# A change to a kernel

A Trainium2 kernel in raw Bass. Each change is traced through the code before it is run; then its result is given, and at the end why.

## The inputs

The reference program's inputs, by name, type and shape:

~~~text
r_bottom_output: float32 [2048, 128]
ids: int32 [2048, 26]
tbl_0: float32 [1250, 128]
tbl_1: float32 [12500, 128]
tbl_2: float32 [1250, 128]
tbl_3: float32 [12500, 128]
tbl_4: float32 [125000, 128]
tbl_5: float32 [1250, 128]
tbl_6: float32 [1000, 128]
tbl_7: float32 [1250, 128]
tbl_8: float32 [12500, 128]
tbl_9: float32 [1250, 128]
tbl_10: float32 [12500, 128]
tbl_11: float32 [12500, 128]
tbl_12: float32 [1250, 128]
tbl_13: float32 [12500, 128]
tbl_14: float32 [1000, 128]
tbl_15: float32 [12500, 128]
tbl_16: float32 [12500, 128]
tbl_17: float32 [1000, 128]
tbl_18: float32 [1250, 128]
tbl_19: float32 [1250, 128]
tbl_20: float32 [1000, 128]
tbl_21: float32 [1000, 128]
tbl_22: float32 [1250, 128]
tbl_23: float32 [1250, 128]
tbl_24: float32 [1250, 128]
tbl_25: float32 [1250, 128]
W_top1: float32 [479, 512]
b_top1: float32 [512]
W_top2: float32 [512, 256]
b_top2: float32 [256]
W_top3: float32 [256, 1]
~~~

## The kernel

This version passes the check below. Lines that stand in the diff are not repeated here, as marked.

~~~python
import concourse.bass as bass
from concourse import mybir
from contextlib import ExitStack
P = 128
BATCH = 2048
TILES = BATCH // P
D = 128
TABLES = 26
SLOTS = TABLES + 1
PAD = 32
GRP = P // 4
NG = SLOTS - 1
N1, N2 = 512, 256
C1 = N1 // P
PAIRS = SLOTS * (SLOTS - 1) // 2
HALF = SLOTS // 2
CHUNKS = [min(P, PAIRS - P * c) for c in range(-(-PAIRS // P))]
ROUND = 4
GROUPS_PER_STEP = 8
GRAM_STEPS = GRP // GROUPS_PER_STEP
ROWS = 3 * PAD + SLOTS
PAIR = 2 * P
PARTS = 3
def pair_row(f, g):
    return f * SLOTS - f * (f + 1) // 2 + g - f - 1
def w1_pieces():
    runs = [(NG * (HALF - r) - HALF + r, NG - r, pair_row(r, r + 1)) for r in range(HALF + 1)]
    runs += [(NG * (HALF - r) - HALF, r, pair_row(NG - r, NG - r + 1)) for r in range(1, HALF)]
    pieces = []
    for at, count, row in runs:
        while count:
            inside = min(count, P - at % P)
            pieces.append((at // P, at % P, inside, row))
            at, count, row = at + inside, count - inside, row + inside
    return pieces
def rounds_of(slots):
    runs = []
    for k in slots:
        if runs and runs[-1][-1] == k - 1 and len(runs[-1]) < ROUND:
            runs[-1].append(k)
        else:
            runs.append([k])
    rounds = []
    for run in runs:
        if rounds and sum(map(len, rounds[-1])) + len(run) <= ROUND:
            rounds[-1].append(run)
        else:
            rounds.append([run])
    return rounds
def build(nc, bottom, ids, tables, w1, b1, w2, b2, w3, out):
    fp32, bf16, fp16, i16 = mybir.dt.float32, mybir.dt.bfloat16, mybir.dt.float16, mybir.dt.int16
    ALU = mybir.AluOpType
    ACT = mybir.ActivationFunctionType
    hot_rows = min(tbl.shape[0] for tbl in tables)
    hot = [f for f in range(TABLES) if tables[f].shape[0] == hot_rows]
    HOT = len(hot)
    HC = -(-hot_rows // P)
    HP = hot_rows // HC
    assert HC * HP == hot_rows and hot_rows <= 2048
    hot_slots = rounds_of([1 + f for f in hot])
    rounds = rounds_of([k for k in range(SLOTS) if k - 1 not in hot])
    ROUNDS = len(rounds)
    COLUMNS = SLOTS - HOT
# ... lines 64 to 69 stand in the diff
        def sb(name, shape, dt=fp32):
            return ctx.enter_context(nc.sbuf_tensor(name, shape, dt))
        def ps(name, shape, dt=fp32):
            return ctx.enter_context(nc.psum_tensor(name, shape, dt))
        def sem(name):
            return ctx.enter_context(nc.semaphore(name))
        ident = sb("ident", [P, P])
        ident_bf = sb("ident_bf", [P, P], bf16)
        ident_fp16 = sb("ident_fp16", [P, P], fp16)
        ids_all = sb("ids_all", [P, TILES, TABLES], mybir.dt.int32)
        ids_hot = sb("ids_hot", [P, HOT, TILES], fp16)
        ids_wide = sb("ids_wide", [P, HOT, BATCH], fp16)
# ... lines 82 to 88 stand in the diff
        X = [sb(f"X{s}", [P, COLUMNS, D]) for s in range(2)]
        XT = [sb(f"XT{s}", [P, P, PAD]) for s in range(2)]
        gram_sb = sb("gram_sb", [P, NG, GRP])
        Z = sb("Z", [P, NG, PAD])
        folded = sb("folded", [P, HALF + 1, NG])
        fill_mask = sb("fill_mask", [P, HALF - 1, HALF - 1])
        ZT = sb("ZT", [P, len(CHUNKS), P])
        bottomT = [sb(f"bottomT{s}", [P, P]) for s in range(2)]
        XT16 = [x[:].rearrange("d p f -> d (p f)").bitcast(i16).rearrange("d (p c) -> d p c", p=P) for x in XT]
        w1_sb = sb("w1_sb", [P, len(CHUNKS) + 1, N1])
        w2_sb = sb("w2_sb", [P, C1, N2])
# ... lines 100 to 106 stand in the diff
        ysum = sb("ysum", [P, 1])
        y = sb("y", [P, TILES])
# ... lines 109 to 116 stand in the diff
        mask_ones = sem("mask_ones")
        mask_ready = sem("mask_ready")
        folded_high = sem("folded_high")
        folded_all = sem("folded_all")
        bottomt_moved = sem("bottomt_moved")
        ident_zero = sem("ident_zero")
        ident_ready = sem("ident_ready")
        pads_zero = sem("pads_zero")
        w1_in = sem("w1_in")
        w2_in = sem("w2_in")
        vecs_in = sem("vecs_in")
        xt_full = [sem(f"xt_full{k}") for k in range(2)]
        xt_moved = [sem(f"xt_moved{k}") for k in range(2)]
        gram_full = sem("gram_full")
        gram_dve = sem("gram_dve")
        gram_act = sem("gram_act")
        z_ready = sem("z_ready")
        zt_full = sem("zt_full")
# ... lines 135 to 142 stand in the diff
        y_ready = sem("y_ready")
        y_out = sem("y_out")
        all_ids_in = sem("all_ids_in")
        ids_hot_ready = sem("ids_hot_ready")
        idents_cast = sem("idents_cast")
        rows_counted = sem("rows_counted")
        rows_wide = sem("rows_wide")
        tab_in = [sem(f"tab_in{u}") for u in range(HOT)]
        tab_cast = [sem(f"tab_cast{k}") for k in range(2)]
        tab_rest = sem("tab_rest")
        tab_last = sem("tab_last")
        wide_full = sem("wide_full")
        wide_moved = sem("wide_moved")
        onehot_ready = sem("onehot_ready")
        hot_full = sem("hot_full")
        hot_moved = sem("hot_moved")
        hot_steps = sem("hot_steps")
        hot_placed = sem("hot_placed")
        load_steps = sem("load_steps")
        gather_steps = sem("gather_steps")
        fold_steps = sem("fold_steps")
        block = ctx.enter_context(nc.Block())
        def slots_of(r):
            return [k for run in rounds[r] for k in run]
        def tables_of(r):
            return [k - 1 for k in slots_of(r) if k > 0]
        moves = [sum(len(rounds[r]) for r in range(k, ROUNDS, 2)) for k in range(2)]
        hot_moves, u0 = [], 0
        for rnd in hot_slots:
            for run in rnd:
                hot_moves.append((u0, run))
                u0 += len(run)
        def moves_before(r):
            return sum(len(rounds[q]) for q in range(r % 2, r, 2))
        def wait(eng, s, value):
            if not (isinstance(value, int) and value <= 0):
                eng.wait_ge(s, value)
        def pipeline(eng, step):
            last = TILES // 2 - 1
            step(0, 0, 0, False, True)
            step(1, 0, 1, True, True)
            with eng.Fori(1, last) as n:
                step(2 * n, n, 0, True, True)
                step(2 * n + 1, n, 1, True, True)
# ... lines 187 to 195 stand in the diff
        def _(sp):
            def load_tile(t, s):
                wait(sp, xt_full[1], per_bank[1] * (t - 1))
                sp.sem_inc(load_steps, 1)
                sp.dma_start(idx[s][:], ids_v[:, t, :]).then_inc(ids_in[s], 16)
                sp.dma_start(X[s][:, 0, :], bottom_v[:, t, :]).then_inc(bottom_in[s], 16)
            load_tile(0, 0)
            sp.dma_start(ids_all[:], ids_v).then_inc(all_ids_in, 16)
            for u, f in enumerate(hot):
                sp.dma_start(tab[u], tables[f].rearrange("(p c) d -> p (c d)", p=HP)).then_inc(tab_in[u], 16)
            load_tile(1, 1)
# ... lines 207 to 214 stand in the diff
                load_tile(2 * n, 0)
                load_tile(2 * n + 1, 1)
            sp.wait_ge(y_ready, TILES)
            sp.dma_start(out.rearrange("(p t) o -> p (t o)", t=TILES), y[:]).then_inc(y_out, 16)
            sp.wait_ge(y_out, 16)
        w1_loads = 1 + len(w1_pieces())
        @block.gpsimd
        def _(pool):
            def gather(t, n, s):
                pool.wait_ge(ids_in[s], 16 * (n + 1))
                wait(pool, xt_full[1], per_bank[1] * (t - 1))
                pool.sem_inc(gather_steps, 1)
                for r in range(ROUNDS):
                    for f in tables_of(r):
                        column = first_column[r] + slots_of(r).index(1 + f)
                        pool.indirect_dma_start(X[s][:, column, :], None, tables[f],
                                                bass.IndirectOffsetOnAxis(idx[s][:, f:f + 1], 0)
                                                ).then_inc(gathered[s][r], 16)
            pool.memset(ident[:], 0.0).then_inc(ident_zero, 1)
            pool.wait_ge(ident_zero, 1)
            pool.affine_select(out=ident[:], in_=ident[:], compare_op=ALU.not_equal, fill=1.0, base=0,
                               pattern=[[-1, P]], channel_multiplier=1).then_inc(ident_ready, 1)
            pool.memset(fill_mask[:], 1.0).then_inc(mask_ones, 1)
            pool.wait_ge(mask_ones, 1)
            pool.affine_select(out=fill_mask[:], in_=fill_mask[:], compare_op=ALU.is_ge, fill=0.0,
                               base=HALF - 2, pattern=[[-1, HALF - 1], [-1, HALF - 1]], channel_multiplier=0).then_inc(mask_ready, 1)
            pool.iota(row_number[:], pattern=[[1, HC]], base=0, channel_multiplier=HC,
                      allow_small_or_imprecise_dtypes=True).then_inc(rows_counted, 1)
            gather(0, 0, 0)
            gather(1, 0, 1)
            with pool.Fori(1, TILES // 2) as n:
                gather(2 * n, n, 0)
                gather(2 * n + 1, n, 1)
        @block.tensor
        def _(pe):
            def spread_ids(k_from, k_to):
                for k in range(k_from, k_to):
                    u, four = k % HOT, k // HOT
                    wait(pe, wide_moved, k - 3)
                    for j in range(4):
                        t = 4 * four + j
                        mm = pe.matmul(spread_banks[k % 4][:, P * j:P * (j + 1)],
                                       ids_hot[:, u, t:t + 1].to_broadcast([P, P]), ident_fp16[:],
                                       start=True, stop=True)
                    mm.then_inc(wide_full, 1)
            def lookup(m, u, part_from, part_to):
                if part_from == 0:
                    pe.wait_ge(onehot_ready, HOT * m + u + 1)
                    wait(pe, hot_moved, HOT * m + u)
# ... lines 264 to 270 stand in the diff
                half = PARTS * HC // 2
                lookup(m, j // 2, half * (j % 2), half * (j % 2 + 1))
            def transposes(t, n, s, r):
                k = r % 2
                if r == 0:
                    pe.wait_ge(bottom_in[s], 16 * (n + 1))
                pe.wait_ge(gathered[s][r], 16 * len(tables_of(r)) * (n + 1))
                wait(pe, xt_moved[k], moves[k] * t + moves_before(r))
                for j in range(len(slots_of(r))):
                    halves = X[s][:, first_column[r] + j, :].bitcast(bf16).rearrange("p (d h) -> p h d", h=2)
                    for h in range(2):
                        mm = pe.transpose(xt_ps[k][:, 2 * j + h, :], halves[:, h, :], ident_bf[:])
                mm.then_inc(xt_full[k], 1)
            def gram(t, s, r):
                if r == 0:
# ... lines 286 to 351 stand in the diff
                gram(t, s, 2)
# ... lines 353 to 358 stand in the diff
            pe.wait_ge(pads_zero, 3)
            spread_ids(0, HOT)
            for u in range(HOT):
                pe.wait_ge(tab_cast[0], u + 1)
# ... lines 363 to 380 stand in the diff
                dst = XT16[s][:, :, 2 * run[0]:2 * (run[0] + m)].rearrange("d (grp q) c -> d c q grp", q=4)
# ... lines 382 to 402 stand in the diff
                dve.wait_ge(z_ready, t + 1)
                wait(dve, zt_full, t)
                dve.tensor_copy(folded[:], Z[:, :, HALF::-1].rearrange("p g f -> p f g")).then_inc(folded_high, 1)
                dve.wait_ge(folded_high, t + 1)
                dve.sem_inc(fold_steps, 1)
                first = PAD * (HALF - 1) + HALF + 1 + PAD + 1
                low = Z[:].rearrange("p g f -> p (g f)")[:, first:first + (PAD + 1) * (HALF - 1)]
                dve.copy_predicated(folded[:, 1:HALF, 0:HALF - 1], fill_mask[:].bitcast(mybir.dt.int32),
                                    low.rearrange("p (r c) -> p r c", c=PAD + 1)[:, :, 0:HALF - 1]
# ... lines 412 to 434 stand in the diff
                                         accum_out=ysum[:]).then_inc(prod_done, 1)
                dve.wait_ge(prod_done, t + 1)
                dve.tensor_copy(y[:, bass.ds(t, 1)], ysum[:]).then_inc(y_ready, 1)
# ... lines 438 to 459 stand in the diff
            dve.memset(t_ps[:], 0.0).then_inc(pads_zero, 1)
# ... lines 461 to 472 stand in the diff
                dve.tensor_tensor(tab[u], tab[u], tab_parts[:, u, 0, :], ALU.subtract).then_inc(tab_rest, 1)
            after_part0(0)
            for u in range(HOT):
                if u + 1 < HOT:
                    after_part0(u + 1)
# ... lines 478 to 484 stand in the diff
            move_zt(TILES - 1)
            layer3(TILES - 1)
        @block.scalar
        def _(act):
# ... lines 489 to 542 stand in the diff
                act.wait_ge(tab_in[u], 16)
                act.copy(tab_parts[:, u, 0, :], tab[u]).then_inc(tab_cast[0], 1)
            def keep_spread(k):
                act.wait_ge(wide_full, k + 1)
                u, four = k % HOT, k // HOT
                act.copy(ids_wide[:, u, 4 * P * four:4 * P * (four + 1)], spread_banks[k % 4]
                         ).then_inc(wide_moved, 1)
            part0(0)
            part0(1)
            keep_spread(0)
            for u in range(HOT):
                act.wait_ge(tab_rest, u + 1)
                act.copy(tab_parts[:, u, 1, :], tab[u]).then_inc(tab_cast[1], 1)
                if u + 2 < HOT:
                    part0(u + 2)
                if u + 1 < HOT:
# ... lines 559 to 570 stand in the diff
    import numpy as _np
    import concourse.bacc as _bacc
    from concourse import mybir as _mybir
    from concourse.bass_utils import run_bass_kernel_spmd as _run
    nc = _bacc.Bacc("TRN2", target_bir_lowering=False, num_devices=1)
    arrays, dram = {}, {}
    for name in _INS:
        a = _np.ascontiguousarray(inputs[name])
        arrays[f"in_{name}_dram"] = a
        dram[name] = nc.dram_tensor(f"in_{name}_dram", a.shape, _mybir.dt.from_np(a.dtype),
                                    kind="ExternalInput").ap()
    out = nc.dram_tensor("out_0_dram", (BATCH, 1), _mybir.dt.float32, kind="ExternalOutput").ap()
    build(nc, dram["r_bottom_output"], dram["ids"], [dram[f"tbl_{f}"] for f in range(TABLES)],
          dram["W_top1"], dram["b_top1"], dram["W_top2"], dram["b_top2"], dram["W_top3"], out)
    r = _run(nc, [arrays], core_ids=[0])
    return r.results[0]["out_0_dram"]
~~~

## The check

Each version is built for the chip and then run in the instruction-level simulator with its race detector on. The run must end, and the outputs must be finite and agree with the reference within bounds. A version can fail by a data race, a semaphore race, a deadlock, NaN or inf, wrong values, a read of memory that it has not written, or a refusal by the build. The simulator fills memory that was never written with NaN and refuses most reads of bytes that still belong to an earlier tile. The race detector takes semaphore waits and drains, with what follows from them, as order. Queue order serves between TensorE's matmuls and transposes, except in the row-tile case below; on another engine it does not order a compute instruction's write after an earlier compute instruction's read, whatever the distance. It also counts as data races, when nothing orders them, two engines on one PSUM bank and 32-partition quadrant, reads included; two matmuls from different row tiles of one tiling mode into one bank and quadrant; and two Pool instructions in which different Q7 cores both read or both write the same 16 partitions, the cores being counted from each operand's start partition. A wait on an engine's compute instruction covers its earlier compute instructions. Most reads of SBUF or PSUM bytes last written under another tensor's name are refused, padding included.

## Change 1, to the kernel above

~~~diff
--- before.py
+++ after.py
@@ -64,6 +64,8 @@
     per_bank = ((ROUNDS + 1) // 2, ROUNDS // 2)
     first_column = [sum(len(run) for rnd in rounds[:r] for run in rnd) for r in range(ROUNDS)]
     hot_buffer = [u % 2 if u < HOT - 1 or HOT % 2 == 0 else 2 for u in range(HOT)]
+    hot_buffers = max(hot_buffer) + 1
+    first_buffer = [u % hot_buffers for u in range(HOT)]
     bottom_v = bottom.rearrange("(p t) d -> p t d", t=TILES)
     ids_v = ids.rearrange("(p t) f -> p t f", t=TILES)
     with ExitStack() as ctx:
@@ -82,7 +84,7 @@
         row_number = sb("row_number", [P, HC], fp16)
         row_wide = sb("row_wide", [P, HC, PAIR], fp16)
         tab_parts = sb("tab_parts", [HP, HOT, PARTS, HC * D], bf16)
-        onehot = [sb(f"onehot{k}", [HP, HC, PAIR], bf16) for k in range(max(hot_buffer) + 1)]
+        onehot = [sb(f"onehot{k}", [HP, HC, PAIR], bf16) for k in range(hot_buffers)]
         hotT = sb("hotT", [P, HOT, BATCH])
         tab = [hotT[0:HP, u, BATCH - HC * D:BATCH] for u in range(HOT)]
         idx = [sb(f"idx{s}", [P, TABLES], mybir.dt.int32) for s in range(2)]
@@ -100,7 +102,6 @@
         b1_sb = sb("b1_sb", [P, C1])
         b2_sb = sb("b2_sb", [P, N2])
         w3_sb = sb("w3_sb", [P, N2])
-        h1 = sb("h1", [P, N1])
         h1T = sb("h1T", [P, C1, P])
         h2 = sb("h2", [P, N2])
         prod = sb("prod", [P, N2])
@@ -109,8 +110,9 @@
         xt_ps = [ps(f"xt_ps{k}", [P, 2 * ROUND, P], bf16) for k in range(2)]
         gram_ps = ps("gram_ps", [P, 2, 512])
         hot_ps = ps("hot_ps", [P, PAIR])
-        t_ps = ps("t_ps", [P, C1, P])
-        h_ps = ps("h_ps", [P, N1])
+        t_ps = ps("t_ps", [P, len(CHUNKS), P])
+        h1_ps = ps("h1_ps", [P, C1, P])
+        h2_ps = ps("h2_ps", [P, 512])
         ids_in = [sem(f"ids_in{s}") for s in range(2)]
         bottom_in = [sem(f"bottom_in{s}") for s in range(2)]
         gathered = [[sem(f"gathered{s}_{r}") for r in range(ROUNDS)] for s in range(2)]
@@ -135,8 +137,6 @@
         zt_moved = sem("zt_moved")
         h1_full = sem("h1_full")
         h1_moved = sem("h1_moved")
-        h1t_full = sem("h1t_full")
-        h1t_moved = sem("h1t_moved")
         h2_full = sem("h2_full")
         h2_moved = sem("h2_moved")
         prod_done = sem("prod_done")
@@ -187,9 +187,11 @@
             step(2 * last, last, 0, True, False)
             step(2 * last + 1, last, 1, True, False)
         SPREADS = HOT * TILES // 4
-        spread_banks = [gram_ps[:, 0, :], gram_ps[:, 1, :], t_ps[:].rearrange("p c n -> p (c n)"), h_ps[:]]
+        spread_banks = [gram_ps[:, 0, :], gram_ps[:, 1, :], h1_ps[:].rearrange("p c n -> p (c n)"), h2_ps[:]]
         def spreads(u):
             return HOT + u * (SPREADS - HOT) // HOT
+        def buffer_of(m, u):
+            return onehot[(first_buffer if isinstance(m, int) and m == 0 else hot_buffer)[u]]
         def late_lookup(t, s):
             return s == 0 and not (isinstance(t, int) and t == 0)
         @block.sync
@@ -207,8 +209,8 @@
             for c, row, count, w_row in w1_pieces():
                 sp.dma_start(w1_sb[row:row + count, c, :], w1[w_row:w_row + count, :]).then_inc(w1_in, 16)
             sp.dma_start(w1_sb[:, len(CHUNKS), :], w1[PAIRS:PAIRS + D, :]).then_inc(w1_in, 16)
-            sp.dma_start(w2_sb[:], w2.rearrange("(p c) n -> p c n", c=C1)).then_inc(w2_in, 16)
-            sp.dma_start(b1_sb[:], b1.rearrange("(p c) -> p c", c=C1)).then_inc(vecs_in, 16)
+            sp.dma_start(w2_sb[:], w2.rearrange("(c p) n -> p c n", c=C1)).then_inc(w2_in, 16)
+            sp.dma_start(b1_sb[:], b1.rearrange("(c p) -> p c", c=C1)).then_inc(vecs_in, 16)
             sp.dma_start(b2_sb[:], b2.rearrange("(o n) -> o n", o=1).to_broadcast([P, N2])).then_inc(vecs_in, 16)
             sp.dma_start(w3_sb[:], w3.rearrange("n o -> o n").to_broadcast([P, N2])).then_inc(vecs_in, 16)
             with sp.Fori(1, TILES // 2) as n:
@@ -264,7 +266,7 @@
                 for k in range(part_from, part_to):
                     part, c = k // HC, k % HC
                     mm = pe.matmul(hot_ps[:], tab_parts[:, u, part, D * c:D * (c + 1)],
-                                   onehot[hot_buffer[u]][:, c, :], start=(k == 0), stop=(k == PARTS * HC - 1))
+                                   buffer_of(m, u)[:, c, :], start=(k == 0), stop=(k == PARTS * HC - 1))
                 if part_to == PARTS * HC:
                     mm.then_inc(hot_full, 1)
             def lookup_segment(m, j):
@@ -286,66 +288,71 @@
                     pe.wait_ge(xt_moved[0], moves[0] * (t + 1))
                     pe.wait_ge(xt_moved[1], moves[1] * (t + 1))
                     pe.wait_ge(hot_placed, len(hot_moves) * (t + 1))
-                wait(pe, gram_dve, GRAM_STEPS * t + r)
-                wait(pe, gram_act, GRAM_STEPS * t + r)
-                for k in range(GROUPS_PER_STEP):
-                    grp = GROUPS_PER_STEP * r + k
-                    four = XT[s][:, 4 * grp:4 * (grp + 1), :]
-                    mm = pe.matmul(gram_ps[0:ROWS, k // 4, (k % 4) * 4 * NG:(k % 4 + 1) * 4 * NG],
-                                   four.rearrange("d q f -> d (q f)")[:, 0:ROWS], four[:, :, 1:SLOTS],
-                                   start=True, stop=True)
-                mm.then_inc(gram_full, 1)
+                for b in range(2):
+                    half = 2 * GRAM_STEPS * t + 2 * r + b
+                    wait(pe, gram_dve, half - 1)
+                    wait(pe, gram_act, half - 1)
+                    for k in range(GROUPS_PER_STEP // 2):
+                        grp = GROUPS_PER_STEP * r + GROUPS_PER_STEP // 2 * b + k
+                        four = XT[s][:, 4 * grp:4 * (grp + 1), :]
+                        mm = pe.matmul(gram_ps[0:ROWS, b, k * 4 * NG:(k + 1) * 4 * NG],
+                                       four.rearrange("d q f -> d (q f)")[:, 0:ROWS], four[:, :, 1:SLOTS],
+                                       start=True, stop=True)
+                    mm.then_inc(gram_full, 1)
             def z_transposes(t):
                 pe.wait_ge(folded_all, t + 1)
                 pairs = folded[:].rearrange("p r c -> p (r c)")[:, HALF:HALF + PAIRS]
                 for c, k in enumerate(CHUNKS):
                     mm = pe.transpose(t_ps[0:k, c, :], pairs[:, P * c:P * c + k], ident[:])
                 mm.then_inc(zt_full, 1)
-            def layer1(t, s):
-                pe.wait_ge(w1_in, 16 * w1_loads)
-                pe.wait_ge(bottomt_moved, t + 1)
-                pe.wait_ge(zt_moved, t + 1)
-                wait(pe, h2_moved, t)
-                for c, k in enumerate(CHUNKS):
-                    pe.matmul(h_ps[:], ZT[0:k, c, :], w1_sb[0:k, c, :], start=(c == 0), stop=False)
-                pe.matmul(h_ps[:], bottomT[s][:], w1_sb[:, len(CHUNKS), :], start=False,
-                          stop=True).then_inc(h1_full, 1)
-            def h1_transposes(t):
-                pe.wait_ge(h1_moved, t + 1)
-                chunks = h1[:].rearrange("b (p c) -> b c p", c=C1)
-                for c in range(C1):
-                    mm = pe.transpose(t_ps[:, c, :], chunks[:, c, :], ident[:])
-                mm.then_inc(h1t_full, 1)
+            def layer1(t, s, c_from, c_to):
+                if c_from == 0:
+                    pe.wait_ge(w1_in, 16 * w1_loads)
+                    pe.wait_ge(bottomt_moved, t + 1)
+                    pe.wait_ge(zt_moved, t + 1)
+                    wait(pe, h1_moved, C1 * t)
+                for c in range(c_from, c_to):
+                    outputs = slice(P * c, P * (c + 1))
+                    for j, k in enumerate(CHUNKS):
+                        pe.matmul(h1_ps[:, c, :], w1_sb[0:k, j, outputs], ZT[0:k, j, :], start=(j == 0), stop=False)
+                    pe.matmul(h1_ps[:, c, :], w1_sb[:, len(CHUNKS), outputs], bottomT[s][:], start=False,
+                              stop=True).then_inc(h1_full, 1)
             def layer2(t):
                 pe.wait_ge(w2_in, 16)
-                pe.wait_ge(h1t_moved, C1 * (t + 1))
+                wait(pe, h2_moved, t)
                 for c in range(C1):
-                    mm = pe.matmul(h_ps[:, 0:N2], h1T[:, c, :], w2_sb[:, c, :], start=(c == 0), stop=(c == C1 - 1))
+                    pe.wait_ge(h1_moved, C1 * t + c + 1)
+                    mm = pe.matmul(h2_ps[:, 0:N2], h1T[:, c, :], w2_sb[:, c, :], start=(c == 0), stop=(c == C1 - 1))
                 mm.then_inc(h2_full, 1)
             def step(t, n, s, mlp, lookups):
                 segments = iter(range(4) if s == 0 else range(4, 2 * HOT - 1))
+                last = s == 1 and not lookups
                 def segment():
                     if lookups:
                         lookup_segment(n + 1, next(segments))
-                transposes(t, n, s, 0)
-                transposes(t, n, s, 1)
+                first = isinstance(t, int) and t == 0
+                if not first:
+                    transposes(t, n, s, 0)
+                    transposes(t, n, s, 1)
                 if late_lookup(t, s):
                     lookup_segment(n, 2 * HOT - 1)
                 if s == 1:
                     segment()
-                transposes(t, n, s, 2)
-                transposes(t, n, s, 3)
                 if mlp:
                     z_transposes(t - 1)
-                transposes(t, n, s, 4)
-                transposes(t, n, s, 5)
+                if not first:
+                    transposes(t, n, s, 2)
+                    transposes(t, n, s, 3)
                 if mlp:
-                    layer1(t - 1, 1 - s)
+                    layer1(t - 1, 1 - s, 0, C1 // 2)
+                if not first:
+                    transposes(t, n, s, 4)
+                    transposes(t, n, s, 5)
+                if mlp:
+                    layer1(t - 1, 1 - s, C1 // 2, C1)
                 segment()
-                if mlp:
-                    h1_transposes(t - 1)
                 gram(t, s, 0)
-                if mlp:
+                if mlp and not last:
                     layer2(t - 1)
                 gram(t, s, 1)
                 segment()
@@ -353,6 +360,8 @@
                 segment()
                 gram(t, s, 3)
                 segment()
+                if last:
+                    layer2(t - 1)
             assert ROUNDS == 6 and GRAM_STEPS == 4 and HOT == 5
             pe.wait_ge(idents_cast, 2)
             pe.wait_ge(ids_hot_ready, HOT)
@@ -363,18 +372,21 @@
                 pe.wait_ge(tab_cast[1], u + 1)
                 pe.wait_ge(tab_last, u + 1)
                 lookup(0, u, 0, PARTS * HC)
+                if u < HOT - 1:
+                    transposes(0, 0, 0, u)
                 spread_ids(spreads(u), spreads(u + 1))
+            transposes(0, 0, 0, 4)
+            transposes(0, 0, 0, 5)
             pe.wait_ge(ident_ready, 1)
             pe.wait_ge(wide_moved, SPREADS)
             pipeline(pe, step)
             z_transposes(TILES - 1)
-            layer1(TILES - 1, 1)
-            h1_transposes(TILES - 1)
+            layer1(TILES - 1, 1, 0, C1)
             layer2(TILES - 1)
         def move_xt(eng, copy, t, n, s, r):
             k = r % 2
             eng.wait_ge(xt_full[k], per_bank[k] * t + r // 2 + 1)
-            wait(eng, gram_full, GRAM_STEPS * (t - 1))
+            wait(eng, gram_full, 2 * GRAM_STEPS * (t - 1))
             j = 0
             for run in rounds[r]:
                 m = len(run)
@@ -382,21 +394,23 @@
                 src = xt_ps[k][:, 2 * j:2 * (j + m), :].bitcast(i16).rearrange("d c (q grp) -> d c q grp", q=4)
                 copy(dst, src).then_inc(xt_moved[k], 1)
                 j += m
-        def move_gram(eng, copy, t, r, quadrants, done):
-            eng.wait_ge(gram_full, GRAM_STEPS * t + r + 1)
-            wait(eng, z_ready, t)
-            for q in quadrants:
-                rows = slice(PAD * q, PAD * (q + 1))
-                src = gram_ps[rows, :, 0:16 * NG].rearrange("p b (m n) -> p b m n", n=4 * NG)
-                dst = gram_sb[rows, :, GROUPS_PER_STEP * r:GROUPS_PER_STEP * (r + 1)]
-                last = copy(dst.rearrange("p g (b m) -> p b m g", b=2), src[:, :, :, NG * q:NG * (q + 1)])
-            last.then_inc(done, 1)
+        def move_gram(eng, copy, t, r, quadrants, done, fine):
+            for first, banks in ((0, 1), (1, 1)) if fine else ((0, 2),):
+                eng.wait_ge(gram_full, 2 * GRAM_STEPS * t + 2 * r + first + banks)
+                wait(eng, z_ready, t)
+                for q in quadrants:
+                    rows = slice(PAD * q, PAD * (q + 1))
+                    src = gram_ps[rows, first:first + banks, 0:16 * NG].rearrange("p b (m n) -> p b m n", n=4 * NG)
+                    group = GROUPS_PER_STEP * r + GROUPS_PER_STEP // 2 * first
+                    dst = gram_sb[rows, :, group:group + GROUPS_PER_STEP // 2 * banks]
+                    last = copy(dst.rearrange("p g (b m) -> p b m g", b=banks), src[:, :, :, NG * q:NG * (q + 1)])
+                last.then_inc(done, banks)
         @block.vector
         def _(dve):
             copy = nc.vector.tensor_copy
             def z_blocks(t):
-                dve.wait_ge(gram_dve, GRAM_STEPS * (t + 1))
-                dve.wait_ge(gram_act, GRAM_STEPS * (t + 1))
+                dve.wait_ge(gram_dve, 2 * GRAM_STEPS * (t + 1))
+                dve.wait_ge(gram_act, 2 * GRAM_STEPS * (t + 1))
                 wait(dve, folded_all, t)
                 dve.transpose(Z[:].rearrange("p g f -> p (g f)"),
                               gram_sb[:].rearrange("p g r -> p (g r)")).then_inc(z_ready, 1)
@@ -412,23 +426,28 @@
                                     ).then_inc(folded_all, 1)
             def one_hot(m, u):
                 wait(dve, wide_moved, u + 1 if isinstance(m, int) and m == 0 else SPREADS)
-                before = [v for v in range(u) if hot_buffer[v] == hot_buffer[u]]
-                if before:
-                    dve.wait_ge(hot_full, HOT * m + before[-1] + 1)
+                if isinstance(m, int) and m == 0:
+                    wait(dve, hot_full, u + 1 - hot_buffers)
+                elif u == 0 and isinstance(m, int) and m == 1:
+                    dve.wait_ge(hot_full, HOT)
                 else:
-                    last = max(v for v in range(HOT) if hot_buffer[v] == hot_buffer[u])
-                    wait(dve, hot_full, HOT * (m - 1) + last + 1)
+                    before = [v for v in range(u) if hot_buffer[v] == hot_buffer[u]]
+                    if before:
+                        dve.wait_ge(hot_full, HOT * m + before[-1] + 1)
+                    else:
+                        last = max(v for v in range(HOT) if hot_buffer[v] == hot_buffer[u])
+                        wait(dve, hot_full, HOT * (m - 1) + last + 1)
                 ids_of = ids_wide[0:HP, u:u + 1, bass.ds(PAIR * m, PAIR)]
-                dve.tensor_tensor(onehot[hot_buffer[u]][:], ids_of.to_broadcast([HP, HC, PAIR]),
+                dve.tensor_tensor(buffer_of(m, u)[:], ids_of.to_broadcast([HP, HC, PAIR]),
                                   row_wide[0:HP], ALU.is_equal).then_inc(onehot_ready, 1)
             def move_zt(t):
                 dve.wait_ge(zt_full, t + 1)
-                wait(dve, h1_full, t)
-                dve.tensor_copy(ZT[:], t_ps[:, 0:len(CHUNKS), :]).then_inc(zt_moved, 1)
+                wait(dve, h1_full, C1 * t)
+                dve.tensor_copy(ZT[:], t_ps[:]).then_inc(zt_moved, 1)
             def layer3(t):
                 dve.wait_ge(h2_full, t + 1)
                 wait(dve, prod_done, t)
-                dve.tensor_tensor(h2[:], h_ps[:, 0:N2], b2_sb[:], ALU.add).then_inc(h2_moved, 1)
+                dve.tensor_tensor(h2[:], h2_ps[:, 0:N2], b2_sb[:], ALU.add).then_inc(h2_moved, 1)
                 dve.wait_ge(h2_moved, t + 1)
                 wait(dve, y_ready, t)
                 dve.scalar_tensor_tensor(prod[:], h2[:], 0.0, w3_sb[:], ALU.max, ALU.mult,
@@ -438,22 +457,23 @@
             def step(t, n, s, mlp, lookups):
                 if lookups and s == 0:
                     one_hot(n + 1, 0)
-                move_xt(dve, copy, t, n, s, 2)
                 if mlp:
                     move_zt(t - 1)
-                move_xt(dve, copy, t, n, s, 4)
+                if not (isinstance(t, int) and t == 0):
+                    move_xt(dve, copy, t, n, s, 2)
+                    move_xt(dve, copy, t, n, s, 4)
                 if lookups:
                     one_hot(n + 1, (1, 3)[s])
-                move_gram(dve, copy, t, 0, (0, 1), gram_dve)
+                move_gram(dve, copy, t, 0, (0, 1), gram_dve, not lookups)
                 if mlp:
                     layer3(t - 1)
-                move_gram(dve, copy, t, 1, (0, 1), gram_dve)
+                move_gram(dve, copy, t, 1, (0, 1), gram_dve, not lookups)
                 if lookups and s == 1:
                     one_hot(n + 1, 4)
-                move_gram(dve, copy, t, 2, (0, 1), gram_dve)
+                move_gram(dve, copy, t, 2, (0, 1), gram_dve, not lookups)
                 if lookups and s == 0:
                     one_hot(n + 1, 2)
-                move_gram(dve, copy, t, 3, (0, 1), gram_dve)
+                move_gram(dve, copy, t, 3, (0, 1), gram_dve, not lookups)
                 z_blocks(t)
             for s in range(2):
                 dve.memset(XT[s][:, :, SLOTS:PAD], 0.0).then_inc(pads_zero, 1)
@@ -461,12 +481,12 @@
             dve.wait_ge(ident_ready, 1)
             dve.tensor_copy(ident_fp16[:], ident[:]).then_inc(idents_cast, 1)
             dve.tensor_copy(ident_bf[:], ident[:]).then_inc(idents_cast, 1)
+            dve.wait_ge(rows_counted, 1)
+            dve.tensor_copy(row_wide[:], row_number[:].rearrange("p (c o) -> p c o", o=1
+                                                                 ).to_broadcast([P, HC, PAIR])).then_inc(rows_wide, 1)
             dve.wait_ge(all_ids_in, 16)
             for u, f in enumerate(hot):
                 dve.tensor_copy(ids_hot[:, u, :], ids_all[:, :, f]).then_inc(ids_hot_ready, 1)
-            dve.wait_ge(rows_counted, 1)
-            dve.tensor_copy(row_wide[:], row_number[:].rearrange("p (c o) -> p c o", o=1
-                                                                 ).to_broadcast([P, HC, PAIR])).then_inc(rows_wide, 1)
             dve.wait_ge(rows_wide, 1)
             def after_part0(u):
                 dve.wait_ge(tab_cast[0], u + 1)
@@ -478,7 +498,12 @@
                 dve.wait_ge(tab_cast[1], u + 1)
                 dve.tensor_tensor(tab_parts[:, u, 2, :], tab[u], tab_parts[:, u, 1, :],
                                   ALU.subtract).then_inc(tab_last, 1)
-                one_hot(0, u)
+                if u < 3:
+                    one_hot(0, u)
+            one_hot(0, 3)
+            move_xt(dve, copy, 0, 0, 0, 2)
+            one_hot(0, 4)
+            move_xt(dve, copy, 0, 0, 0, 4)
             dve.wait_ge(mask_ready, 1)
             dve.wait_ge(vecs_in, 48)
             pipeline(dve, step)
@@ -489,54 +514,54 @@
             copy = nc.scalar.copy
             def move_bottom(t, s):
                 act.wait_ge(xt_moved[0], moves[0] * t + 1)
-                wait(act, h1_full, t - 1)
+                wait(act, h1_full, C1 * (t - 1))
                 act.copy(bottomT[s][:].rearrange("d (q grp) -> d q grp", q=4),
                          XT[s][:, :, 0].rearrange("d (grp q) -> d q grp", q=4)).then_inc(bottomt_moved, 1)
-            def move_h1(t):
-                act.wait_ge(h1_full, t + 1)
-                wait(act, h1t_full, t)
-                act.copy(h1[:], h_ps[:]).then_inc(h1_moved, 1)
-            def relu_h1(t):
-                act.wait_ge(h1t_full, t + 1)
-                wait(act, h2_full, t)
-                for c in range(C1):
-                    act.activation(h1T[:, c, :], t_ps[:, c, :], ACT.Relu,
-                                   bias=b1_sb[:, c:c + 1]).then_inc(h1t_moved, 1)
+            def relu_h1(t, c_from, c_to):
+                for c in range(c_from, c_to):
+                    act.wait_ge(h1_full, C1 * t + c + 1)
+                    wait(act, h2_full, t)
+                    act.activation(h1T[:, c, :], h1_ps[:, c, :], ACT.Relu,
+                                   bias=b1_sb[:, c:c + 1]).then_inc(h1_moved, 1)
             def keep_hot(m, u):
                 act.wait_ge(hot_full, HOT * m + u + 1)
                 act.sem_inc(hot_steps, 1)
                 act.copy(hotT[:, u, bass.ds(PAIR * m, PAIR)], hot_ps[:]).then_inc(hot_moved, 1)
             def place_hot(t, n, s):
                 act.wait_ge(hot_moved, HOT * (n + 1))
-                wait(act, gram_full, GRAM_STEPS * (t - 1))
+                wait(act, gram_full, 2 * GRAM_STEPS * (t - 1))
                 act.sem_inc(hot_steps, 1)
                 for u0, run in hot_moves:
                     dst = XT[s][:, :, run[0]:run[0] + len(run)].rearrange("d (grp q) c -> d c q grp", q=4)
                     src = hotT[:, u0:u0 + len(run), bass.ds(P * t, P)].rearrange("d c (q grp) -> d c q grp", q=4)
                     act.copy(dst, src).then_inc(hot_placed, 1)
             def step(t, n, s, mlp, lookups):
-                move_xt(act, copy, t, n, s, 0)
-                move_xt(act, copy, t, n, s, 1)
+                first = isinstance(t, int) and t == 0
+                if not first:
+                    move_xt(act, copy, t, n, s, 0)
+                    move_xt(act, copy, t, n, s, 1)
                 if late_lookup(t, s):
                     keep_hot(n, HOT - 1)
-                move_xt(act, copy, t, n, s, 3)
+                if not first:
+                    move_xt(act, copy, t, n, s, 3)
                 place_hot(t, n, s)
-                move_xt(act, copy, t, n, s, 5)
+                if mlp:
+                    relu_h1(t - 1, 0, C1 // 2)
+                if not first:
+                    move_xt(act, copy, t, n, s, 5)
                 move_bottom(t, s)
                 if mlp:
-                    move_h1(t - 1)
+                    relu_h1(t - 1, C1 // 2, C1)
                 if lookups and s == 1:
                     keep_hot(n + 1, 2)
-                if mlp:
-                    relu_h1(t - 1)
-                move_gram(act, copy, t, 0, (2, 3), gram_act)
-                move_gram(act, copy, t, 1, (2, 3), gram_act)
+                move_gram(act, copy, t, 0, (2, 3), gram_act, not lookups)
+                move_gram(act, copy, t, 1, (2, 3), gram_act, not lookups)
                 if lookups and s == 0:
                     keep_hot(n + 1, 0)
-                move_gram(act, copy, t, 2, (2, 3), gram_act)
+                move_gram(act, copy, t, 2, (2, 3), gram_act, not lookups)
                 if lookups and s == 1:
                     keep_hot(n + 1, 3)
-                move_gram(act, copy, t, 3, (2, 3), gram_act)
+                move_gram(act, copy, t, 3, (2, 3), gram_act, not lookups)
                 if lookups and s == 0:
                     keep_hot(n + 1, 1)
             def part0(u):
@@ -559,12 +584,14 @@
                     keep_spread(u + 1)
             for u in range(HOT):
                 keep_hot(0, u)
+                if u in (0, 1, 3):
+                    move_xt(act, copy, 0, 0, 0, u)
                 for k in range(spreads(u), spreads(u + 1)):
                     keep_spread(k)
+            move_xt(act, copy, 0, 0, 0, 5)
             act.wait_ge(vecs_in, 48)
             pipeline(act, step)
-            move_h1(TILES - 1)
-            relu_h1(TILES - 1)
+            relu_h1(TILES - 1, 0, C1)
 _INS = (["r_bottom_output", "ids"] + [f"tbl_{f}" for f in range(TABLES)]
         + ["W_top1", "b_top1", "W_top2", "b_top2", "W_top3"])
 def kernel(**inputs):
~~~

### Trace

1. Hunks in order.
 - `hot_buffers`, `first_buffer`: a three-buffer rotation of `onehot` for m = 0.
 - `onehot` sized by `hot_buffers`; SBUF `h1` removed.
 - PSUM: `t_ps` shrinks to 3 chunks, `h_ps` becomes `h1_ps` [P, 4, 128] plus `h2_ps` [P, 512].
 - `h1t_full`, `h1t_moved` removed.
 - `spread_banks` now uses `h1_ps`, `h2_ps`; `buffer_of` added.
 - `w2_sb`, `b1_sb` loads regrouped to `(c p)`.
 - PE: `gram` split per bank; `layer1` writes transposed hidden chunks; `h1_transposes` removed; `layer2` waits per chunk; `step` reordered, with `last` moving `layer2`; tile 0's transposes go into the prelude.
 - `move_xt`, `move_gram`, `z_blocks`: counts doubled, `fine` added.
 - DVE: `one_hot` waits, `move_zt`, `layer3`, `step` and prelude.
 - ACT: `move_h1` removed, `relu_h1` per chunk, `step` and prelude.

2. PSUM space. `xt_ps` takes 2 banks (8·128·2 = 2048 bytes each), `gram_ps` 2, `hot_ps` 1 (1024 bytes), `t_ps` 1 (1536), `h1_ps` 1 (2048), `h2_ps` 1 (2048). With each tensor on its own banks this is 8 of 8. `h1_ps` is exactly one bank, since 4·128·4 = 2048.

3. Prelude lookups. HOT = 5 gives `hot_buffer` [0,1,0,1,2] and `first_buffer` [0,1,2,0,1]. `one_hot(0, 3)` reuses buffer 0 after `hot_full` ≥ 1; `one_hot(0, 4)` reuses buffer 1 after ≥ 2. The first m = 1 write waits for `hot_full` ≥ 5, after every m = 0 read. Buffer reuse is ordered.

4. Does the prelude lock up? PE issues lookup u, then `transposes(0, 0, 0, u)` for u < 4. Round 2 needs round 0 moved (ACT at u = 0), round 3 needs round 1 (ACT at u = 1). DVE issues `one_hot(0, 3)` before `move_xt` of round 2, so PE's lookup 3 is fed. Round 4 follows DVE's round 2 move, and round 5 follows ACT's at u = 3. This part progresses.

5. Gram counts. Half h waits for h − 1 completed halves on both readers, while its bank was last used by half h − 2. At t = 0, r = 1, b = 0, h = 2 and the wait is 1; coarse readers step 0 to 2, so the whole previous pair is read. Fine readers give 1 after bank 0, which is the bank then overwritten. The split respects the banks.

6. Layout of the new layer 1. `w1_sb[0:k, j, outputs]` against `ZT[0:k, j, :]` yields hidden feature on partitions and batch along the free dimension. Feature P·c + p matches the regrouped `b1_sb` and `w2_sb`. `start` clears the bank's written-bits, but earlier chunks in the bank are already complete, and clearing bits does not clear data, as the Trainium skill's PSUM page states. Values are sound here.

7. Rows 95–127 of `t_ps` chunk 2: `dve.memset(t_ps[:], 0.0)` writes them, and transposes write only 0:95. `ZT[0:k, …]` is used in layer 1 and no foreign bytes are read.

8. Who shares the `h1_ps` bank? PE runs `layer1(t - 1, 1 - s, 0, C1 // 2)`. At t = 1 it writes chunk 0, whose last matmul does `.then_inc(h1_full, 1)`, then goes straight on to chunk 1. Its only wait on ACT's reads is `wait(pe, h1_moved, C1 * t)` under `c_from == 0`, which is 0 for the first tile. ACT runs `relu_h1(0, 0, 2)`: `act.wait_ge(h1_full, 1)`, then reads `h1_ps[:, 0, :]` over all 128 partitions.

9. Does another line order ACT's read of chunk 0 against PE's write of chunk 1? ACT's earlier waits in that step are `xt_full` for rounds 0, 1 and 3 and, in `place_hot`, `hot_moved`. PE issues transposes 2 and 3 before `layer1`, so those waits do not cover chunk 1. In the other direction PE waits for nothing from `relu_h1` before chunk 1. Before chunks 2 and 3, transposes 4 and 5 wait for moves of rounds 2 and 3, and ACT's round 3 move precedes `relu_h1`. The accesses stay unordered.

10. Disjoint columns do not help. The PSUM page says a TensorE write and a ScalarE read in one bank and 32-partition quadrant collide whatever the address, and the check counts that as a data race. The old `relu_h1` waited for `h1t_full`, incremented after all four transposes; that wait went with the removed block. The conflict recurs with every tile, including the epilogue's `layer1(TILES - 1, 1, 0, C1)` beside `relu_h1(TILES - 1, 0, C1)`.

11. Last step, t = 15. PE has `last` true, so `layer2(14)` comes after `gram(15, 1, 3)`. DVE still runs `move_gram` 0, then `layer3(14)`, waiting for `h2_full` ≥ 15, which only `layer2(14)` supplies. By then `gram_dve` is 8·15 + 2 = 122. PE's `gram` r = 2, b = 0 has half 124 and needs 123. PE and DVE then wait on each other for ever. This is a second, independent fault.

12. The remaining order of `h2_ps`: `layer2` waits for `h2_moved`, and `layer3` waits for `h2_full`, so that bank is handed over whole. The first use after spreading follows `pe.wait_ge(wide_moved, SPREADS)`.

13. Ranking. Two faults are certain by the printed lines: the unordered PE write and ACT read in the `h1_ps` bank from t = 1, and the PE–DVE cycle at t = 15. The bank conflict is met some fourteen tiles earlier, so the forecast is a data race; a hang is the alternative if races are reported only after the run ends.

Verdict before the run: it fails with a data race (chance of passing: 2 in 100).

### Result

The version was refused by the build.

~~~text
ValueError: Your last dimension for in_b_top1_dram ap.ap=[[1, 128], [128, 4]] isn't contiguous! This results in O(n) DMAs for 1 element each. Fix or silence with `dma_start(..., allow_slow_non_contiguous=True)` or `with nc.allow_non_contiguous_dma(reason=...)`, which add [1, 1] padding
  line 610, in kernel: build(nc, dram["r_bottom_output"], dram["ids"], [dram[f"tbl_{f}"] for f in range(TABLES)],
  line 197, in build: @block.sync
  line 213, in _: sp.dma_start(b1_sb[:], b1.rearrange("(c p) -> p c", c=C1)).then_inc(vecs_in, 16)
~~~

## Trying a fix

The message shows `b1.rearrange("(c p) -> p c", c=C1)` as [[1, 128], [128, 4]]: step 1 over 128 partitions, then four elements 128 apart. The last dimension is not contiguous, and the change's `b1_sb` load brought that. The old `(p c)` order steps by 1 there. A repair needs one feature order in `b1_sb`, `w2_sb` and layer 1. Restoring `(p c)` in both loads and taking every fourth `w1_sb` column gives feature C1·p + c on chunk c; silencing the message would leave the scattered load. The build stopped before steps 8 to 11 could show. No PSUM bank is spare, so `relu_h1` has to wait for all four chunks. The last step's `layer3` has to follow `gram` 3, as its `layer2` does.

~~~diff
--- before.py
+++ after.py
@@ -210,6 +210,6 @@
                 sp.dma_start(w1_sb[row:row + count, c, :], w1[w_row:w_row + count, :]).then_inc(w1_in, 16)
             sp.dma_start(w1_sb[:, len(CHUNKS), :], w1[PAIRS:PAIRS + D, :]).then_inc(w1_in, 16)
-            sp.dma_start(w2_sb[:], w2.rearrange("(c p) n -> p c n", c=C1)).then_inc(w2_in, 16)
-            sp.dma_start(b1_sb[:], b1.rearrange("(c p) -> p c", c=C1)).then_inc(vecs_in, 16)
+            sp.dma_start(w2_sb[:], w2.rearrange("(p c) n -> p c n", c=C1)).then_inc(w2_in, 16)
+            sp.dma_start(b1_sb[:], b1.rearrange("(p c) -> p c", c=C1)).then_inc(vecs_in, 16)
             sp.dma_start(b2_sb[:], b2.rearrange("(o n) -> o n", o=1).to_broadcast([P, N2])).then_inc(vecs_in, 16)
             sp.dma_start(w3_sb[:], w3.rearrange("n o -> o n").to_broadcast([P, N2])).then_inc(vecs_in, 16)
@@ -313,5 +313,5 @@
                     wait(pe, h1_moved, C1 * t)
                 for c in range(c_from, c_to):
-                    outputs = slice(P * c, P * (c + 1))
+                    outputs = slice(c, N1, C1)
                     for j, k in enumerate(CHUNKS):
                         pe.matmul(h1_ps[:, c, :], w1_sb[0:k, j, outputs], ZT[0:k, j, :], start=(j == 0), stop=False)
@@ -466,5 +466,6 @@
                     one_hot(n + 1, (1, 3)[s])
                 move_gram(dve, copy, t, 0, (0, 1), gram_dve, not lookups)
-                if mlp:
+                last = s == 1 and not lookups
+                if mlp and not last:
                     layer3(t - 1)
                 move_gram(dve, copy, t, 1, (0, 1), gram_dve, not lookups)
@@ -476,4 +477,6 @@
                 move_gram(dve, copy, t, 3, (0, 1), gram_dve, not lookups)
                 z_blocks(t)
+                if last:
+                    layer3(t - 1)
             for s in range(2):
                 dve.memset(XT[s][:, :, SLOTS:PAD], 0.0).then_inc(pads_zero, 1)
@@ -520,5 +523,5 @@
             def relu_h1(t, c_from, c_to):
                 for c in range(c_from, c_to):
-                    act.wait_ge(h1_full, C1 * t + c + 1)
+                    act.wait_ge(h1_full, C1 * (t + 1))
                     wait(act, h2_full, t)
                     act.activation(h1T[:, c, :], h1_ps[:, c, :], ACT.Relu,
~~~

Both loads return to forms that built before, and the strided columns match them. PE reaches chunks 2 and 3 without ACT's round 5 move, so the fuller wait in `relu_h1` closes no cycle. At t = 15 DVE reads every gram half before it waits for `layer2(14)`. The new risks are the stepped slice of `w1_sb` and whatever the refused build still hides, such as an increment by 2 in `move_gram`. A pass is more likely than not. Chance of passing: 73 in 100.

The patched version passed the check.

The run confirms that the five edits together build and pass the check; the patched version was not run on a chip. The patch cures the build fault. No run tested the `relu_h1` or `layer3` hunk alone. "`relu_h1` has to wait" and "`layer3` has to follow" say too much: PE could wait for `h1_moved` between chunks, and an earlier `layer2` would also break the cycle. ACT's first two chunks lose their overlap with PE's last two.

## Why change 1 failed

The deciding rule comes from the message: in raw Bass, as here, the builder refuses a DMA whose last dimension is not contiguous, unless the call or its context allows it. The Trainium skill's DMA page agrees in part: a strided last dimension lowers to one descriptor per element, which it treats as a cost and not as a ban. Before the change the `(p c)` grouping protected the bias load. The regrouped `w2` load kept `n` innermost, so it was not the one at fault.

On a chip. The build refuses this version, so no program exists and nothing reaches a chip.

The trace in hindsight. Step 1 listed the regrouped loads, and step 6 used `b1_sb` only to confirm that feature 128c + p matches the layout. No step wrote out the DMA's steps and counts; the load was assumed legal because its values were right.

Step 13 ranked only faults met while running, though a build refusal precedes both, so its forecast of a data race was wrong.

The reasoning of steps 8 to 10 (PE write beside ACT read in the `h1_ps` bank) and step 11 (PE–DVE cycle at t = 15: 122 reached, 123 needed) holds on recount, but the version with these two faults never ran. The patched version has neither: ACT waits for `C1 * (t + 1)`, and `layer3(t - 1)` comes after `z_blocks(t)` in the last step.

To carry over. When a change regroups a DMA's `rearrange`, write out the access pattern of the DRAM side as [step, count] pairs and check that the last dimension steps 1, or that the slow form is allowed on purpose, besides checking that the values land in the right places.
